# Single-op scalar steps on GpSimd, and a new order for the third weight matrix and the late row transposes in the setup stage

A Trainium2 kernel in raw Bass, reviewed for correctness before it was run.

## The reference

~~~python
import numpy as np
import jax
import jax.numpy as jnp
def _softmax(x, axis=-1):
    return jax.nn.softmax(x, axis=axis)
def _gelu(x):
    return jax.nn.gelu(x, approximate=True)
def _silu(x):
    return jax.nn.silu(x)
def _sigmoid(x):
    return jax.nn.sigmoid(x)
def _layernorm(x, axis=-1, eps=1e-05):
    m = jnp.mean(x, axis=axis, keepdims=True)
    v = jnp.var(x, axis=axis, keepdims=True)
    return (x - m) / jnp.sqrt(v + eps)
def _scatter_add(tgt, idx, src, axis=0):
    return tgt.at[idx].add(src)
def _segment_sum(src, seg, n):
    return jax.ops.segment_sum(src, seg, n)
kernel_name = 'mk_vit_tower_d1_tok_img4096_r4_139fcb'
def setup_inputs(seed: int=0):
    np.random.seed(seed)
    _w = jnp.asarray
    def _rec_inputs():
        import jax
        import jax.numpy as jnp
        _rk = jax.random.key(seed)
        x = -0.00348982 + 0.707501 * jax.random.normal(jax.random.fold_in(_rk, 1), (16, 128, 64, 2), jnp.float32)
        return x
    x = _rec_inputs()
    def _L0_tok_setup():
        import jax, jax.numpy as jnp
        import numpy as np
        H, N, S, CH, LEN = (128, 64, 128, 1, 1024)
        def _s4d_kernel(log_dt, C, B, inv_A_real, A_imag, L):
            dt = jnp.exp(log_dt)
            Cc = C[..., 0] + 1j * C[..., 1]
            Bc = B[..., 0] + 1j * B[..., 1]
            A = -jnp.exp(inv_A_real) + 1j * A_imag
            rep = H // A.shape[0]
            A = jnp.tile(A, (rep, 1))
            Bc = jnp.tile(Bc, (rep, 1))
            dtA = A * dt[:, None]
            Cc = Bc[None, :, :] * Cc
            Cc = Cc * (jnp.exp(dtA) - 1.0) / A
            ell = jnp.arange(L, dtype=jnp.float32)
            V = jnp.exp(dtA[:, :, None] * ell)
            K = 2.0 * jnp.einsum('chn,hnl->chl', Cc, V).real
            return K.astype(jnp.float32)
        key = jax.random.key(seed)
        k1, k2 = jax.random.split(key, 2)
        log_dt = jax.random.uniform(k1, (H,), minval=float(np.log(0.001)), maxval=float(np.log(0.1))).astype(jnp.float32)
        inv_A_real = jnp.full((S, N), float(np.log(0.5)), dtype=jnp.float32)
        A_imag = jnp.tile((np.pi * jnp.arange(N, dtype=jnp.float32))[None, :], (S, 1))
        B = jnp.stack([jnp.ones((S, N), jnp.float32), jnp.zeros((S, N), jnp.float32)], axis=-1)
        C = (jax.random.normal(k2, (CH, H, N, 2)) * 0.5 ** 0.5).astype(jnp.float32)
        return {'log_dt': log_dt, 'C': C, 'B': B, 'inv_A_real': inv_A_real, 'A_imag': A_imag, 'L': LEN}
    _L0_tok_all = _L0_tok_setup()
    _L0_tok_in = {k: v for k, v in _L0_tok_all.items() if k in ('log_dt', 'B', 'inv_A_real', 'A_imag')}
    del _L0_tok_all
    def _L0_attn_setup():
        import jax, jax.numpy as jnp
        import numpy as np
        NEG_INF = -1e+30
        def rotary_pos_emb(x):
            B, T, H, D = x.shape
            exponents = (jnp.arange(0, D, 2)[:D // 2] // D).astype(jnp.float32)
            freqs = 1.0 / jnp.power(jnp.float32(1000.0), exponents)
            theta = jnp.arange(T, dtype=jnp.float32)[:, None] * freqs[None, :]
            cos = jnp.cos(theta)[None, :, None, :]
            sin = jnp.sin(theta)[None, :, None, :]
            xr = x.astype(jnp.float32).reshape(B, T, H, D // 2, 2)
            x0, x1 = (xr[..., 0], xr[..., 1])
            out = jnp.stack([x0 * cos - x1 * sin, x0 * sin + x1 * cos], axis=-1)
            return out.reshape(B, T, H, D).astype(x.dtype)
        def attention_fwd(x, wq, wk, wv, wo, n_heads=32):
            B, T, C = x.shape
            hd = C // n_heads
            xq = (x @ wq.T).reshape(B, T, n_heads, hd)
            xk = (x @ wk.T).reshape(B, T, n_heads, hd)
            xv = (x @ wv.T).reshape(B, T, n_heads, hd)
            xq = rotary_pos_emb(xq)
            xk = rotary_pos_emb(xk)
            scale = hd ** (-0.5)
            scores = jnp.einsum('bqhd,bkhd->bhqk', xq, xk) * scale
            causal = jnp.tril(jnp.ones((T, T), dtype=bool))
            scores = jnp.where(causal[None, None], scores, NEG_INF)
            probs = jax.nn.softmax(scores.astype(jnp.float32), axis=-1).astype(xq.dtype)
            out = jnp.einsum('bhqk,bkhd->bqhd', probs, xv).reshape(B, T, C)
            return out @ wo.T
        key = jax.random.key(seed)
        ks = jax.random.split(key, 5)
        B, T, C = (2, 512, 1024)
        s = 0.02
        return {'x': jax.random.normal(ks[0], (B, T, C), jnp.float32), 'wq': jax.random.normal(ks[1], (C, C), jnp.float32) * s, 'wk': jax.random.normal(ks[2], (C, C), jnp.float32) * s, 'wv': jax.random.normal(ks[3], (C, C), jnp.float32) * s, 'wo': jax.random.normal(ks[4], (C, C), jnp.float32) * s}
    _L0_attn_all = _L0_attn_setup()
    _L0_attn_in = {k: v for k, v in _L0_attn_all.items() if k in ('wq', 'wk', 'wv', 'wo')}
    del _L0_attn_all
    def _L0_ffn_setup():
        import jax, jax.numpy as jnp
        import numpy as np
        B, S, K, N = (4, 512, 1024, 1024)
        QMAX = 127.0
        key = jax.random.key(seed)
        k1, k2, k3, k4 = jax.random.split(key, 4)
        inp = jax.random.normal(k1, (B, S, K), dtype=jnp.float32)
        qweight_t = jax.random.randint(k2, (K, N), -127, 128, dtype=jnp.int8)
        wscale = jax.random.uniform(k3, (N,), dtype=jnp.float32, minval=0.001, maxval=0.02)
        bias = jax.random.normal(k4, (N,), dtype=jnp.float32)
        return {'inp': inp, 'qweight_t': qweight_t, 'wscale': wscale, 'bias': bias}
    _L0_ffn_all = _L0_ffn_setup()
    _L0_ffn_in = {k: v for k, v in _L0_ffn_all.items() if k in ('qweight_t', 'wscale', 'bias')}
    del _L0_ffn_all
    return {'x': x, 'L0_tok_log_dt': _L0_tok_in['log_dt'], 'L0_tok_B': _L0_tok_in['B'], 'L0_tok_inv_A_real': _L0_tok_in['inv_A_real'], 'L0_tok_A_imag': _L0_tok_in['A_imag'], 'L0_attn_wq': _L0_attn_in['wq'], 'L0_attn_wk': _L0_attn_in['wk'], 'L0_attn_wv': _L0_attn_in['wv'], 'L0_attn_wo': _L0_attn_in['wo'], 'L0_ffn_qweight_t': _L0_ffn_in['qweight_t'], 'L0_ffn_wscale': _L0_ffn_in['wscale'], 'L0_ffn_bias': _L0_ffn_in['bias']}
def reference(x, L0_tok_log_dt, L0_tok_B, L0_tok_inv_A_real, L0_tok_A_imag, L0_attn_wq, L0_attn_wk, L0_attn_wv, L0_attn_wo, L0_ffn_qweight_t, L0_ffn_wscale, L0_ffn_bias):
    import jax
    import jax.numpy as jnp
    def _L0_tok_ref(log_dt, C, B, inv_A_real, A_imag, L):
        import jax, jax.numpy as jnp
        import numpy as np
        H, N, S, CH, LEN = (128, 64, 128, 1, 1024)
        def _s4d_kernel(log_dt, C, B, inv_A_real, A_imag, L):
            dt = jnp.exp(log_dt)
            Cc = C[..., 0] + 1j * C[..., 1]
            Bc = B[..., 0] + 1j * B[..., 1]
            A = -jnp.exp(inv_A_real) + 1j * A_imag
            rep = H // A.shape[0]
            A = jnp.tile(A, (rep, 1))
            Bc = jnp.tile(Bc, (rep, 1))
            dtA = A * dt[:, None]
            Cc = Bc[None, :, :] * Cc
            Cc = Cc * (jnp.exp(dtA) - 1.0) / A
            ell = jnp.arange(L, dtype=jnp.float32)
            V = jnp.exp(dtA[:, :, None] * ell)
            K = 2.0 * jnp.einsum('chn,hnl->chl', Cc, V).real
            return K.astype(jnp.float32)
        return _s4d_kernel(log_dt, C, B, inv_A_real, A_imag, L)
    def _L0_attn_ref(x, wq, wk, wv, wo):
        import jax, jax.numpy as jnp
        import numpy as np
        NEG_INF = -1e+30
        def rotary_pos_emb(x):
            B, T, H, D = x.shape
            exponents = (jnp.arange(0, D, 2)[:D // 2] // D).astype(jnp.float32)
            freqs = 1.0 / jnp.power(jnp.float32(1000.0), exponents)
            theta = jnp.arange(T, dtype=jnp.float32)[:, None] * freqs[None, :]
            cos = jnp.cos(theta)[None, :, None, :]
            sin = jnp.sin(theta)[None, :, None, :]
            xr = x.astype(jnp.float32).reshape(B, T, H, D // 2, 2)
            x0, x1 = (xr[..., 0], xr[..., 1])
            out = jnp.stack([x0 * cos - x1 * sin, x0 * sin + x1 * cos], axis=-1)
            return out.reshape(B, T, H, D).astype(x.dtype)
        def attention_fwd(x, wq, wk, wv, wo, n_heads=32):
            B, T, C = x.shape
            hd = C // n_heads
            xq = (x @ wq.T).reshape(B, T, n_heads, hd)
            xk = (x @ wk.T).reshape(B, T, n_heads, hd)
            xv = (x @ wv.T).reshape(B, T, n_heads, hd)
            xq = rotary_pos_emb(xq)
            xk = rotary_pos_emb(xk)
            scale = hd ** (-0.5)
            scores = jnp.einsum('bqhd,bkhd->bhqk', xq, xk) * scale
            causal = jnp.tril(jnp.ones((T, T), dtype=bool))
            scores = jnp.where(causal[None, None], scores, NEG_INF)
            probs = jax.nn.softmax(scores.astype(jnp.float32), axis=-1).astype(xq.dtype)
            out = jnp.einsum('bhqk,bkhd->bqhd', probs, xv).reshape(B, T, C)
            return out @ wo.T
        return attention_fwd(x, wq, wk, wv, wo)
    def _L0_ffn_ref(inp, qweight_t, wscale, bias):
        import jax, jax.numpy as jnp
        import numpy as np
        B, S, K, N = (4, 512, 1024, 1024)
        QMAX = 127.0
        Bb, Ss, Kk = inp.shape
        x = inp.reshape(Bb * Ss, Kk)
        amax = jnp.max(jnp.abs(x), axis=1, keepdims=True)
        iscale = amax / QMAX
        q = jnp.clip(jnp.round(x / jnp.maximum(iscale, 1e-12)), -QMAX, QMAX).astype(jnp.int8)
        d = jnp.matmul(q, qweight_t, preferred_element_type=jnp.int32)
        out = d.astype(jnp.float32) * iscale * wscale[None, :] + bias[None, :]
        return out.reshape(Bb, Ss, -1)
    h = _L0_tok_ref(L0_tok_log_dt, x, L0_tok_B, L0_tok_inv_A_real, L0_tok_A_imag, 1024)
    h = h + _L0_attn_ref(_layernorm(h, axis=-1), L0_attn_wq, L0_attn_wk, L0_attn_wv, L0_attn_wo)
    h = h + _L0_ffn_ref(_layernorm(h, axis=-1), L0_ffn_qweight_t, L0_ffn_wscale, L0_ffn_bias)
    return h
_drawn_inputs = setup_inputs
def setup_inputs(seed=0):
    import zlib
    import numpy as np
    out = dict(_drawn_inputs(seed))
    spreads = {'L0_tok_inv_A_real': (-0.6931471824645996, 0.2)}
    factors = {}
    for name, (base, spread) in spreads.items():
        noise = np.random.default_rng([zlib.crc32(name.encode()), seed]).standard_normal(out[name].shape)
        drawn = base * np.exp(spread * noise) if base else spread * noise
        out[name] = jnp.asarray(drawn.astype(out[name].dtype))
    for name, factor in factors.items():
        out[name] = (out[name] * factor).astype(out[name].dtype)
    return out
~~~

## The kernel before

This version passed the check below.

Parts that the change does not touch are left out, as marked.

~~~python
from contextlib import ExitStack
import concourse.bass as bass
from concourse import mybir
F32 = mybir.dt.float32
F16 = mybir.dt.float16
BF16 = mybir.dt.bfloat16
I32 = mybir.dt.int32
I8 = mybir.dt.int8
ALU = mybir.AluOpType
ACT = mybir.ActivationFunctionType
AX_X = mybir.AxisListType.X
P = 128
TWO_PI = 6.283185307179586
LOG2E = 1.4426950408889634
LN2_HI, LN2_LO = 0.693145751953125, 1.42860682030941723e-06
PI2_HI, PI2_MID, PI2_LO = 6.28125, 0.0019350051879882812, 3.0199159819567e-07
ROUND = 12582912.0
SIN_SCALE = 6.2831850
EPS = 1e-5
ROOT_STEPS = 6
MASKED = -1e30
X_SCALE = 256.0
W_TOP = 16384.0
P_SCALE = 16384.0
V_SHIFT = 2.0 ** -11
C_IDENT, C_MASK, C_COS, C_SIN, C_QUARTER, C_QBIAS, C_POWER, C_EPS, C_3HALVES, C_STEP, C_COLS = (
    0, 128, 256, 257, 258, 259, 260, 261, 262, 263, 391)
def times(pool, out, x, factor):
    return pool.tensor_scalar(out, x, factor, 0.0, ALU.mult, ALU.add)
def plus(pool, out, x, term):
    return pool.tensor_scalar(out, x, term, 1.0, ALU.add, ALU.mult)
def fused(eng, chain, out, in0, scalar, in1, op0, op1, between=None):
    between = out if between is None else between
    chain((times if op0 == ALU.mult else plus)(eng, between, in0, scalar))
    chain(eng.tensor_tensor(out, between, in1, op1))
def exp_steps(eng, chain, x, k, r, p, two_k, k_int):
    chain(eng.tensor_scalar(k, x, LOG2E, ROUND, ALU.mult, ALU.add))
    chain(eng.tensor_scalar(k, k, ROUND, -126.0, ALU.subtract, ALU.max))
    chain(eng.tensor_scalar(k, k, 127.0, None, ALU.min))
    fused(eng, chain, r, k, -LN2_HI, x, ALU.mult, ALU.add)
    fused(eng, chain, r, k, -LN2_LO, r, ALU.mult, ALU.add, between=p)
    chain(eng.tensor_scalar(r, r, -0.35, 0.35, ALU.max, ALU.min))
    chain(times(eng, p, r, 1.0 / 5040))
    for c in (1.0 / 720, 1.0 / 120, 1.0 / 24, 1.0 / 6, 0.5, 1.0):
        fused(eng, chain, p, p, c, r, ALU.add, ALU.mult)
    chain(eng.tensor_scalar(k, k, 127.0, 8388608.0, ALU.add, ALU.mult))
    chain(eng.tensor_copy(k_int, k))
    chain(eng.tensor_copy(two_k, k_int.bitcast(F32)))
def vit_block(nc, x, log_dt, B, inv_A_real, A_imag, wq, wk, wv, wo, w8, wscale, bias, consts, out):
    NB, H, N, _ = x.shape
    L = out.shape[2]
    NA = L // P
    HALF = L // 2
    HEADS, HD = 32, 32
    WAVES = HEADS // 4
    HC = 8
    NCH = H // HC
    assert (NB * NA, H, 2 * N, HEADS * HD) == (P, P, P, L)
    k_dram = nc.dram_tensor("k_dram", (NB * NA, H, P), F32, kind="Internal").ap()
    with ExitStack() as ctx:
        def sb(name, shape, dt=F32, c=ctx):
            return c.enter_context(nc.sbuf_tensor(name, shape, dt))
        def sem(name):
            return ctx.enter_context(nc.semaphore(name))
# ... lines 65 to 80 left out
        def part_of(space, start, *dims):
# ... lines 82 to 84 left out
            t = space[:, start:start + size]
            names = "abcd"[:len(dims)]
            if len(dims) > 1:
                t = t.rearrange(f"p ({' '.join(names)}) -> p {' '.join(names)}", **{c: d for c, d in zip(names[1:], dims[1:])})
            return t, start + size
        w_in = [[sem(f"w_in{place}{j}") for j in range(NA)] for place in range(2)]
        chain_w = sem("chain_w")
# ... lines 92 to 95 left out
        def tile_in(m, j):
            return w_in[m % 2][j]
        def tile_arrived(eng, m, j):
            eng.wait_ge(tile_in(m, j), 16 * (m // 2 + 1))
        TURNS = 2 * NA
        def turn_of(g):
            m, t = divmod(g, TURNS)
            return m, t // NA, t % NA
        def weights_turned(pe, bank, tiles, g):
            m, hf, k = turn_of(g)
# ... lines 106 to 116 left out
        def weights_low(dve, bank, g):
            m, hf, k = turn_of(g)
            dve.wait_ge(wt_high, g + 1)
            dve.scalar_tensor_tensor(out=wl[:, m, k, hf * HALF:(hf + 1) * HALF],
                                     in0=bank.rearrange("p j c -> p (j c)"), scalar=wscl[:, m:m + 1],
                                     in1=wh[:, m, k, hf * HALF:(hf + 1) * HALF],
                                     op0=ALU.mult, op1=ALU.subtract).then_inc(wt_taken, 1)
        def tile_largest(dve, m, mx, tile, j):
            tile_arrived(dve, m, j)
            return dve.tensor_reduce(mx[:, j:j + 1], tile, AX_X, ALU.max, apply_absolute_value=True)
        def tiles_largest(dve, m, top, mx):
            dve.tensor_reduce(top, mx, AX_X, ALU.max).then_inc(max_rdy, 1)
# ... lines 129 to 131 left out
        def power(dve, chain, m, allmx):
            dve.wait_ge(all_rdy, m + 1)
            chain(dve.tensor_scalar(allmx, allmx, 1e-30, None, ALU.max))
            chain(dve.tensor_scalar(allmx.bitcast(I32), allmx.bitcast(I32), 0x7F800000, None, ALU.bitwise_and))
            chain(dve.reciprocal(wscl[:, m:m + 1], allmx))
            chain(dve.tensor_scalar(unscale[:, m:m + 1], allmx, 1.0 / W_TOP, None, ALU.mult))
            dve.tensor_scalar(wscl[:, m:m + 1], wscl[:, m:m + 1], W_TOP, None, ALU.mult).then_inc(scale_rdy, 1)
            dve.wait_ge(scale_rdy, m + 1)
        with ExitStack() as s12:
            def tb(name, shape, dt=F32, c=s12):
                return c.enter_context(nc.sbuf_tensor(name, shape, dt))
# ... lines 143 to 150 left out
            NT = 2 + 2 * NA + 2 * NB
            groups = [(g, g + 4) for g in range(0, 2 * NB, 4)] + [(2 * NB, 2 * NB + 2)]
            groups += [(g, g + 4) for g in range(2 * NB + 2, NT, 4)]
            X_GROUPS = 2 * NB // 4
            with ExitStack() as s1:
                params_in, x_in = sem("params_in"), sem("x_in")
                chain_s, dup_rdy, uw_rdy = sem("chain_s"), sem("dup_rdy"), sem("uw_rdy")
                small_act, small_rdy = sem("small_act"), sem("small_rdy")
                tr_full, tr_taken = sem("tr_full"), sem("tr_taken")
                wi = tb("wi", [P, N + 1], I32, s1)
                WB = 4
                w1, at = part_of(spare[0], 0, 24, N)
                ang1, at = part_of(spare[0], at, 2, NA, N)
                k1, at = part_of(spare[0], at, 2, NA, N)
                mg1, at = part_of(spare[0], at, NA, N)
                g1, at = part_of(spare[1], 0, 2, NA, N)
                t1, at = part_of(spare[1], at, NA, N)
# ... lines 168 to 173 left out
                def tile(m, j):
                    return tiles1[j // 4][:, j % 4] if m == 1 else nat[:, j]
                xd, _ = part_of(wh[:, 1].rearrange("p k n -> p (k n)").bitcast(F32), 0, 2, NB, N, 2)
                ps_t = s1.enter_context(nc.psum_tensor("ps_t", [P, 4, 4, P], F32))
                ps_w = s1.enter_context(nc.psum_tensor("ps_w", [P, WB, 4, P], F32))
                def source(t):
                    if t < 2 * NB:
                        both_rows = xd[:, t // NB, t % NB]
                    elif t < 2 * NB + 2:
                        both_rows = fr[:, t - 2 * NB]
                    else:
                        t -= 2 * NB + 2
                        both_rows = uw[:, t // NA, t % NA]
                    return both_rows.rearrange("p n r -> p (n r)")
                block = s1.enter_context(nc.Block())
                @block.sync
# ... lines 190 to 199 left out
                                sp.wait_ge(max_rdy, 1)
                                sp.wait_ge(wt_full, NA * (j // 4 + 1))
                            sp.dma_start(tile(m, j), mats[m][j * P:(j + 1) * P, :]).then_inc(tile_in(m, j), 16)
                        if m == 0:
                            sp.dma_start(xn, x.rearrange("c h n r -> h c n r")).then_inc(x_in, 16)
                @block.gpsimd
                def _(pool):
                    n = [0]
                    def chain(ins):
                        n[0] += 1
                        ins.then_inc(chain_s, 1)
                        pool.wait_ge(chain_s, n[0])
                    def s(i):
                        return w1[:, i, :]
                    pool.wait_ge(params_in, 64)
                    bb = par[:, 1:3].rearrange("p r n -> p (r n)").rearrange("p (n r) -> p n r", r=2)
                    exp_steps(pool, chain, *(ex[:, c] for c in range(5)), wi[:])
                    fused(pool, chain, ex[:, 5], ex[:, 3], 1.0, ex[:, 4], ALU.add, ALU.mult)
                    er, dt, ai = ex[:, 5, 0:N], ex[:, 5, N:N + 1], par[:, 0]
                    over_partitions(pool, 0, allmxs[:, 0:1], tops[:, 0:1])
                    chain(pool.tensor_scalar(s(5), er, dt, -1.0, ALU.mult, ALU.mult))
                    chain(times(pool, s(6), ai, dt))
                    decay = s(5)
                    chain(pool.tensor_scalar(s(7), s(6), 1.0 / TWO_PI, ROUND, ALU.mult, ALU.add))
                    chain(plus(pool, s(7), s(7), -ROUND))
                    for part in (PI2_HI, PI2_MID, PI2_LO):
                        fused(pool, chain, s(6), s(7), -part, s(6), ALU.mult, ALU.add, between=s(0))
                    chain(times(pool, s(8), s(6), 1.0 / TWO_PI))
                    frac = s(8)
                    for row in range(2):
                        pool.tensor_copy(fr[:, 0, :, row], frac)
                        pool.tensor_copy(fr[:, 1, :, row], decay)
                    exp_steps(pool, chain, decay, s(0), s(1), s(2), s(3), wi[:, 0:N])
                    fused(pool, chain, s(9), s(2), 1.0, s(3), ALU.add, ALU.mult)
                    chain(pool.tensor_tensor(s(10), s(2), s(3), ALU.mult))
                    fused(pool, chain, s(10), s(3), -1.0, s(10), ALU.add, ALU.add, between=s(1))
                    over_partitions(pool, 1, allmxs[:, 1:2], tops[:, 1:2])
                    chain(plus(pool, s(11), frac, ROUND))
                    chain(plus(pool, s(11), s(11), -ROUND))
                    chain(pool.tensor_tensor(s(12), frac, s(11), ALU.subtract))
                    chain(times(pool, s(13), frac, 0.5))
                    chain(times(pool, s(14), frac, float(P)))
                    chain(plus(pool, s(15), s(14), ROUND))
                    chain(plus(pool, s(15), s(15), -ROUND))
                    chain(pool.tensor_tensor(s(14), s(14), s(15), ALU.subtract))
                    for a in range(NA):
                        times(pool, ang1[:, 0, a], s(14), float(a))
                        pool.tensor_scalar(ang1[:, 1, a], s(14), float(a), 0.25, ALU.mult, ALU.add)
                        last = times(pool, mg1[:, a], decay, float(P * a))
                    chain(last)
                    chain(pool.tensor_scalar(k1, ang1, ROUND, ROUND, ALU.add, ALU.subtract))
                    pool.tensor_tensor(ang1, ang1, k1, ALU.subtract).then_inc(small_rdy, 1)
                    over_partitions(pool, 2, allmxs[:, 2:3], tops[:, 2:3])
                    chain(pool.tensor_tensor(s(0), er, er, ALU.mult))
                    chain(pool.tensor_tensor(s(1), ai, ai, ALU.mult))
                    chain(pool.tensor_tensor(s(20), s(0), s(1), ALU.add))
                    pool.wait_ge(small_act, 4)
                    chain(pool.tensor_tensor(s(16), s(13), s(13), ALU.mult))
                    chain(pool.tensor_tensor(s(16), s(16), s(9), ALU.mult))
                    fused(pool, chain, s(16), s(16), -2.0, s(10), ALU.mult, ALU.add)
                    chain(pool.tensor_tensor(s(17), s(12), s(9), ALU.mult))
                    chain(pool.tensor_tensor(s(0), s(16), bb[:, :, 0], ALU.mult))
                    chain(pool.tensor_tensor(s(1), s(17), bb[:, :, 1], ALU.mult))
                    chain(pool.tensor_tensor(s(18), s(0), s(1), ALU.subtract))
                    chain(pool.tensor_tensor(s(0), s(16), bb[:, :, 1], ALU.mult))
                    chain(pool.tensor_tensor(s(1), s(17), bb[:, :, 0], ALU.mult))
                    chain(pool.tensor_tensor(s(19), s(0), s(1), ALU.add))
                    chain(pool.tensor_tensor(s(0), s(18), er, ALU.mult))
                    chain(pool.tensor_tensor(s(1), s(19), ai, ALU.mult))
                    chain(pool.tensor_tensor(s(21), s(1), s(0), ALU.subtract))
                    chain(pool.tensor_tensor(s(0), s(19), er, ALU.mult))
                    chain(pool.tensor_tensor(s(1), s(18), ai, ALU.mult))
                    pool.tensor_tensor(s(22), s(1), s(0), ALU.add).then_inc(small_rdy, 1)
                @block.vector
                def _(dve):
                    n = [0]
                    def chain(ins):
                        n[0] += 1
                        ins.then_inc(chain_w, 1)
                        dve.wait_ge(chain_w, n[0])
                    def largest(m, part=range(NA)):
                        for j in part:
                            last = tile_largest(dve, m, mx[:, m], tile(m, j), j)
                        if NA - 1 in part:
                            chain(last)
                            tiles_largest(dve, m, tops[:, m:m + 1], mx[:, m])
                    def scale(m):
                        power(dve, chain, m, allmxs[:, m:m + 1])
                    def low(m, part=range(TURNS)):
                        for t in part:
                            g = TURNS * m + t
                            weights_low(dve, ps_w[:, g % WB], g)
                    def factors():
                        dve.wait_ge(small_rdy, 2)
                        chain(dve.reciprocal(w1[:, 20], w1[:, 20]))
                        chain(dve.tensor_tensor(w1[:, 21], w1[:, 21], w1[:, 20], ALU.mult))
# ... lines 296 to 299 left out
                        for r in range(2):
                            last = dve.tensor_tensor(g1[:, r], ang1[:, 1 - r], mg1, ALU.mult)
                        chain(last)
                        dve.tensor_tensor(t1, g1[:, 0], dr, ALU.mult)
                        dve.tensor_tensor(k1[:, 0], g1[:, 1], dim, ALU.mult)
                        dve.tensor_tensor(mg1, g1[:, 0], dim, ALU.mult)
                        chain(dve.tensor_tensor(k1[:, 1], g1[:, 1], dr, ALU.mult))
                        dve.tensor_tensor(t1, t1, k1[:, 0], ALU.subtract)
                        chain(dve.tensor_tensor(mg1, mg1, k1[:, 1], ALU.add))
                        dve.tensor_scalar(uw[:, 0, :, :, 0], t1, 2.0, None, ALU.mult).then_inc(uw_rdy, 1)
                        dve.tensor_scalar(uw[:, 0, :, :, 1], mg1, -2.0, None, ALU.mult).then_inc(uw_rdy, 1)
                        dve.tensor_scalar(uw[:, 1, :, :, 0], mg1, -2.0, None, ALU.mult).then_inc(uw_rdy, 1)
                        dve.tensor_scalar(uw[:, 1, :, :, 1], t1, -2.0, None, ALU.mult).then_inc(uw_rdy, 1)
                    largest(0)
                    scale(0)
                    low(0)
                    largest(1)
                    largest(2, range(2))
                    scale(1)
                    largest(2, range(2, NA))
                    low(1)
                    scale(2)
                    low(2, range(4))
                    factors()
                    low(2, range(4, TURNS))
                    dve.wait_ge(consts_in, 16)
                    dve.tensor_copy(identb[:], ident)
                @block.scalar
                def _(act):
                    def into_rows(g):
                        a, b = groups[g]
                        act.wait_ge(tr_full, g + 1)
                        act.activation(rows[:, a:b], ps_t[:, g % 4, 0:b - a], ACT.Copy).then_inc(tr_taken, 1)
                    def matrix_high(m, part=range(TURNS)):
                        act.wait_ge(scale_rdy, m + 1)
                        for t in part:
                            g = TURNS * m + t
                            weights_high(act, ps_w[:, g % WB], g)
                    matrix_high(0)
                    act.wait_ge(x_in, 16)
                    for part in range(2):
                        for row in range(2):
                            act.activation(xd[:, part, :, :, row], xn[:, :, :, part], ACT.Copy).then_inc(dup_rdy, 1)
                    for g in range(X_GROUPS):
                        into_rows(g)
                    matrix_high(1, range(8))
                    act.wait_ge(small_rdy, 1)
                    act.activation(w1[:, 12], w1[:, 12], ACT.Sin, scale=SIN_SCALE).then_inc(small_act, 1)
                    act.activation(w1[:, 13], w1[:, 13], ACT.Sin, scale=SIN_SCALE).then_inc(small_act, 1)
                    act.activation(ang1, ang1, ACT.Sin, scale=SIN_SCALE).then_inc(small_act, 1)
                    act.activation(mg1, mg1, ACT.Exp).then_inc(small_act, 1)
                    matrix_high(1, range(8, TURNS))
                    matrix_high(2, range(8))
                    for g in range(X_GROUPS, len(groups)):
                        into_rows(g)
                    matrix_high(2, range(8, TURNS))
                @block.tensor
                def _(pe):
                    def row_group(g):
                        a, b = groups[g]
                        if g >= 4:
                            pe.wait_ge(tr_taken, g - 3)
                        for t in range(a, b):
                            last = pe.transpose(ps_t[:, g % 4, t - a], source(t), ident)
                        last.then_inc(tr_full, 1)
                    pe.wait_ge(consts_in, 16)
                    for g in range(3 * TURNS):
                        if g == TURNS:
                            pe.wait_ge(dup_rdy, 4)
                            for group in range(X_GROUPS):
                                row_group(group)
                        if g == 2 * TURNS + 8:
                            pe.wait_ge(uw_rdy, 4)
                            for group in range(X_GROUPS, len(groups)):
                                row_group(group)
                        if g >= WB:
                            pe.wait_ge(wt_taken, g - WB + 1)
                        weights_turned(pe, ps_w[:, g % WB], [tile(turn_of(g)[0], j) for j in range(NA)], g)
            with ExitStack() as s2:
                turn_rdy, expo_rdy = sem("turn_rdy"), sem("expo_rdy")
                ang_rdy, rnd_rdy, sin_rdy = sem("ang_rdy"), sem("rnd_rdy"), sem("sin_rdy")
                mag_rdy, f2_rdy = sem("mag_rdy"), sem("f2_rdy")
                f1a_rdy, f1b_rdy = sem("f1a_rdy"), sem("f1b_rdy")
                k_full, k_taken = sem("k_full"), sem("k_taken")
                k_stored = [sem("k_stored0"), sem("k_stored1")]
                step_in = sem("step_in")
                GP = HC // 4
                QUAD = 4
                tiles = nat[:].rearrange("p j c -> p (j c)")
                mags, _ = part_of(spare[0], 0, QUAD, HC, P)
                mags2, at = part_of(tiles, 0, QUAD, HC, P)
                angs, _ = part_of(spare[1], 0, 4, HC, P)
                angs2, at = part_of(tiles, at, 3, HC, P)
                rnd, at = part_of(tiles, at, HC, P)
                f1a, at = part_of(spare[2], 0, 2, HC, NB, NA)
                f1b, at = part_of(spare[2], at, 2, HC, NB, NA)
                ANGS, AHEAD = 7, 5
                step_row = tb("step_row", [P, P], F32, s2)
                steps = step_row[:]
                kst = tb("kst", [P, 2, 4, P], F32, s2)
                ps_k = s2.enter_context(nc.psum_tensor("ps_k", [P, 8, 4, P], F32))
                def mag(q):
                    return mags[:, q % QUAD] if q % (2 * QUAD) < QUAD else mags2[:, q % QUAD]
                def ang(q):
                    q %= ANGS
                    return angs[:, q] if q < 4 else angs2[:, q - 4]
                def hs(q):
                    return slice(q * HC, (q + 1) * HC)
                block = s2.enter_context(nc.Block())
                @block.sync
# ... lines 410 to 417 left out
                def _(pool):
                    pool.wait_ge(step_in, 16)
                    def turns(q):
                        if q >= ANGS:
                            pool.wait_ge(f2_rdy, q - ANGS + 1)
                        pool.tensor_tensor(ang(q), steps.unsqueeze(1).to_broadcast([P, HC, P]),
                                           frac_row[:, hs(q)].unsqueeze(2).to_broadcast([P, HC, P]),
                                           ALU.mult).then_inc(turn_rdy, 1)
                    for q in range(AHEAD):
                        turns(q)
# ... lines 428 to 436 left out
                def _(dve):
                    def angles(q):
                        dve.wait_ge(turn_rdy, q + 1)
                        if q >= 1:
                            dve.wait_ge(ang_rdy, q)
                        a = ang(q)
                        dve.tensor_scalar(rnd, a, quarter, ROUND, ALU.add, ALU.add).then_inc(rnd_rdy, 1)
                        dve.wait_ge(rnd_rdy, q + 1)
                        dve.scalar_tensor_tensor(out=a, in0=rnd, scalar=ROUND, in1=a,
                                                 op0=ALU.subtract, op1=ALU.subtract).then_inc(ang_rdy, 1)
                    def first(q):
                        if q >= 2:
# ... lines 449 to 513 left out
        xth, xtl = sb("xth", [P, NA, P], F16), sb("xtl", [P, NA, P], F16)
        qr, kr = sb("qr", [P, L]), sb("kr", [P, L])
        qt, kt = sb("qt", [P, 2, NA, P], F16), sb("kt", [P, 2, NA, P], F16)
        vh = sb("vh", [P, HEADS, HD + 1], F16)
        vl = sb("vl", [P, HEADS, HD], F16)
        pr = sb("pr", [P, 2, 4, P])
        pt = sb("pt", [P, 2, 2, 4, P], F16)
        o = sb("o", [P, HEADS, HD])
        ot = sb("ot", [P, 2, NA, P], F16)
        q8 = ot[:, 0].bitcast(BF16)
        q8t = ot[:, 1].bitcast(BF16)
        wsc, bia = sb("wsc", [P, L]), sb("bia", [P, L])
        negmax = sb("negmax", [P, 2, 4])
        rden = sb("rden", [P, 2, 4])
        coef = sb("coef", [P, 5])
        st = sb("st", [P, 2, 20])
        quant = sb("quant", [P, 3])
        pj = ctx.enter_context(nc.psum_tensor("pj", [P, 2, HALF], F32))
        sc = ctx.enter_context(nc.psum_tensor("sc", [P, 2, 4, P], F32))
        ptp = ctx.enter_context(nc.psum_tensor("ptp", [P, 2, 4, P], F32))
        ops = ctx.enter_context(nc.psum_tensor("ops", [P, 2, 4, P], F32))
        rows_in, ready3, coef_rdy = sem("rows_in"), sem("ready3"), sem("coef_rdy")
        kl_in, h_in, stored = sem("kl_in"), sem("h_in"), sem("stored")
        dch, pch = sem("dch"), sem("pch")
        stats_rdy, root_rdy = [sem("stats1"), sem("stats2")], [sem("root1"), sem("root2")]
        sum1, sum2 = sem("sum1"), sem("sum2")
        masked, den_rdy = sem("masked"), sem("den_rdy")
        x_rdy, x_full, x_high, x_low = sem("x_rdy"), sem("x_full"), sem("x_high"), sem("x_low")
        q_full, q_sin, q_rot = sem("q_full"), sem("q_sin"), sem("q_rot")
        k_full3, k_sin, k_rot = sem("k_full3"), sem("k_sin"), sem("k_rot")
        v_full, v_high, v_low = sem("v_full"), sem("v_high"), sem("v_low")
        qt_full, qt_high, qt_low = sem("qt_full"), sem("qt_high"), sem("qt_low")
        kt_full, kt_high, kt_low = sem("kt_full"), sem("kt_high"), sem("kt_low")
        s_full, max_taken, p_rdy = sem("s_full"), sem("max_taken"), sem("p_rdy")
        pt_full, pt_high, pt_low = sem("pt_full"), sem("pt_high"), sem("pt_low")
        pv_full, o_normed = sem("pv_full"), sem("o_normed")
        o_full, o_high, o_low = sem("o_full"), sem("o_high"), sem("o_low")
        op_full, op_taken = sem("op_full"), sem("op_taken")
        x2_rdy, hbias_rdy, q8_rdy = sem("x2_rdy"), sem("hbias_rdy"), sem("q8_rdy")
        q8_full, q8_taken = sem("q8_full"), sem("q8_taken")
        f_full, f_taken, out_rdy = sem("f_full"), sem("f_taken"), sem("out_rdy")
        def need(eng, s, value):
            if not isinstance(value, int) or value > 0:
                eng.wait_ge(s, value)
        def head(w, j):
            return 16 * (w // 4) + 4 * j + w % 4
        def hs_(t, hf):
            return t[:, hf * HALF:(hf + 1) * HALF]
        k_rows = k_dram.rearrange("(c a) h s -> c h a s", a=NA)
        def batch_of(ap, b):
            return ap[b] if isinstance(b, int) else ap[bass.ds(b, 1)].rearrange("o h a s -> (o h) a s")
        def out_of(b):
            return out[b] if isinstance(b, int) else out[bass.ds(b, 1)].rearrange("o h l -> (o h) l")
        wo_tiles = [hb[:], tmp[:], pr[:].rearrange("p b j t -> p (b j t)"), pt[:].rearrange("p b r j t -> p (b r j t)").bitcast(F32),
                    o[:].rearrange("p h d -> p (h d)"), ot[:].rearrange("p r k t -> p (r k t)").bitcast(F32), wsc[:], bia[:]]
        w8_words = [wo_tiles[j].bitcast(I32).rearrange("p (k c) -> p k c", c=L // 4) for j in (0, 1)]
        w8_in, w8_rdy, chain_o = sem("w8_in"), sem("w8_rdy"), sem("chain_o")
        O_TURNS = range(3 * TURNS, 4 * TURNS)
        o_mx, o_top, o_all = rden[:].rearrange("p w j -> p (w j)"), negmax[:, 0, 0:1], negmax[:, 1, 0:1]
        def turns_after(n):
            return O_TURNS[5 * (n - 2):5 * (n - 1)] if n >= 2 else ()
        def o_bank(g):
            return (ops, sc)[g // 2 % 2][:, g % 2]
        block = ctx.enter_context(nc.Block())
        @block.sync
        def _(sp):
# ... lines 580 to 591 left out
            load_kernel(1)
            sp.wait_ge(wt_full, 4 * TURNS)
            for n, words in enumerate(w8_words):
                sp.dma_start(words, w8.rearrange("(k p) n -> p k n", p=P)[:, 4 * n:4 * n + 4]).then_inc(w8_in, 16)
            sp.dma_start(wsc[:], wscale.rearrange("(o n) -> o n", o=1).to_broadcast([P, L])).then_inc(rows_in, 16)
            sp.dma_start(bia[:], bias.rearrange("(o n) -> o n", o=1).to_broadcast([P, L])).then_inc(rows_in, 16)
            def iteration(i, prev=True, after=True):
                if after:
# ... lines 600 to 612 left out
        def _(pool):
            def add_bias(b):
                pool.wait_ge(x2_rdy, b + 1)
                pool.tensor_tensor(hb[:], hb[:], bia[:], ALU.add).then_inc(hbias_rdy, 1)
            def inverse_root(b, which):
                pool.wait_ge(stats_rdy[which], b + 1)
# ... lines 619 to 636 left out
            for n, words in enumerate(w8_words):
                pool.tensor_copy(wf[:, 4 * n:4 * n + 4].rearrange("p k n -> p (k n)"),
                                 words.rearrange("p k c -> p (k c)").bitcast(I8)).then_inc(w8_rdy, 1)
            pool.wait_ge(rows_in, 32)
            def iteration(i, prev=True, after=True):
                if prev:
# ... lines 643 to 654 left out
        def _(dve):
# ... lines 656 to 681 left out
            def quantise(b):
                linked(dve.tensor_scalar(quant[:, 1:2], quant[:, 0:1], 1.0 / 127.0, None, ALU.mult), 5 * b + 2)
                linked(dve.tensor_scalar(quant[:, 2:3], quant[:, 1:2], 1e-12, None, ALU.max), 5 * b + 3)
                linked(dve.reciprocal(quant[:, 2:3], quant[:, 2:3]), 5 * b + 4)
                dve.tensor_scalar(tmp[:], tmp[:], quant[:, 2:3], ROUND, ALU.mult, ALU.add).then_inc(dch, 1)
            def rounded(b):
                dve.wait_ge(dch, 5 * b + 5)
                dve.tensor_scalar(q8.rearrange("p k t -> p (k t)"), tmp[:], ROUND, None, ALU.subtract).then_inc(q8_rdy, 1)
            def low_part(b, hf, bank, high_done, psum_scale, high, low, done):
                dve.wait_ge(high_done, 2 * b + hf + 1)
                ks = slice(4 * hf, 4 * hf + 4)
                dve.scalar_tensor_tensor(out=low[:, ks], in0=bank[:, hf], scalar=psum_scale,
                                         in1=high[:, ks], op0=ALU.mult, op1=ALU.subtract).then_inc(done, 1)
            def values_low(b, hf):
                dve.wait_ge(v_high, 2 * b + hf + 1)
                hh = slice(16 * hf, 16 * hf + 16)
                dve.scalar_tensor_tensor(out=vl[:, hh], in0=pj[:, hf].rearrange("p (j d) -> p j d", d=HD), scalar=V_SHIFT / X_SCALE,
                                         in1=vh[:, hh, 0:HD], op0=ALU.mult, op1=ALU.subtract).then_inc(v_low, 1)
            def probabilities_low(i, w):
                dve.wait_ge(pt_high, WAVES * i + w + 1)
                dve.scalar_tensor_tensor(out=pt[:, w % 2, 1], in0=ptp[:, w % 2], scalar=P_SCALE, in1=pt[:, w % 2, 0],
                                         op0=ALU.mult, op1=ALU.subtract).then_inc(pt_low, 1)
            def rotate(b, hf, sin_done, c, dst, done):
                dve.wait_ge(sin_done, 2 * b + hf + 1)
# ... lines 706 to 708 left out
                dve.scalar_tensor_tensor(out=d3[:, :, 1], in0=s3[:, :, 1], scalar=c, in1=t3[:, :, 0],
                                         op0=ALU.mult, op1=ALU.add).then_inc(done, 1)
            def add_mask(i, w):
                dve.wait_ge(s_full, WAVES * i + w + 1)
                s4 = sc[:, w % 2]
                dve.tensor_tensor(s4, s4, mask.unsqueeze(1).to_broadcast([P, 4, P]), ALU.add).then_inc(masked, 1)
            def maxima(i, w):
                dve.wait_ge(masked, WAVES * i + w + 1)
# ... lines 717 to 734 left out
            def residual(b, hf):
# ... lines 736 to 738 left out
                dve.scalar_tensor_tensor(out=hs_(hb, hf), in0=pj[:, hf], scalar=coef[:, 4:5], in1=hs_(hb, hf),
                                         op0=ALU.mult, op1=ALU.add).then_inc(op_taken, 1)
            for m, sc_ in ((0, HD ** -0.5 / X_SCALE), (1, 1.0 / X_SCALE)):
                for r, t in enumerate((cosine, sine)):
                    dve.tensor_scalar(coef[:, 2 * m + r:2 * m + r + 1], t, unscale[:, m:m + 1], sc_,
                                      ALU.mult, ALU.mult).then_inc(coef_rdy, 1)
            dve.memset(vh[:, :, HD:HD + 1], 1.0).then_inc(coef_rdy, 1)
            dve.wait_ge(coef_rdy, 5)
            queries = (q_sin, coef[:, 0:1], qr, q_rot)
            keys = (k_sin, coef[:, 2:3], kr, k_rot)
# ... lines 749 to 770 left out
            dve.tensor_scalar(coef[:, 4:5], unscale[:, 2:3], unscale[:, 3:4], 1.0 / V_SHIFT,
                              ALU.mult, ALU.mult).then_inc(coef_rdy, 1)
            dve.wait_ge(coef_rdy, 6)
            kernel_statistics(1)
            for n in range(2, 6):
# ... lines 776 to 783 left out
            for b, parts in ((0, qt_parts), (0, kt_parts), (1, x_parts)):
                for hf in range(2):
                    low_part(b, hf, *parts)
            dve.wait_ge(rows_in, 32)
            def iteration(i, prev=True, nxt=True, after=True):
                for step in range(WAVES + 2):
# ... lines 790 to 854 left out
        def _(act):
# ... lines 856 to 891 left out
            o_parts = (ops, o_full, 1.0, ot[:, 0], o_high)
            act.wait_ge(coef_rdy, 5)
            for hf in range(2):
                high_part(0, hf, *x_parts)
# ... lines 896 to 938 left out
        def _(pe):
            def transposes(src, hf, bank, full):
                for k in range(4):
                    last = pe.transpose(bank[:, hf, k], src[:, 4 * hf + k], ident)
                last.then_inc(full, 1)
            def products(m, hf, high, low, full, parts=range(3)):
                hx = slice(hf * HALF, (hf + 1) * HALF)
                todo = [(k, a, w) for k in range(NA) for a, w in ((high, wh), (high, wl), (low, wh))]
# ... lines 947 to 995 left out
            for m, full, taken in ((0, q_full, None), (1, k_full3, q_rot), (2, v_full, k_rot)):
                for hf in range(2):
# ... lines 998 to 1000 left out
                    for g in turns_after(2 * m + hf):
                        pe.wait_ge(wt_taken, g - 3)
                        weights_turned(pe, o_bank(g), wo_tiles, g)
            pe.wait_ge(wt_taken, 4 * TURNS)
            for hf in range(2):
                transposes(q3, hf, sc, qt_full)
# ... lines 1007 to 1102 left out
_INS = ["x", "L0_tok_log_dt", "L0_tok_B", "L0_tok_inv_A_real", "L0_tok_A_imag", "L0_attn_wq", "L0_attn_wk",
        "L0_attn_wv", "L0_attn_wo", "L0_ffn_qweight_t", "L0_ffn_wscale", "L0_ffn_bias"]
def kernel(**inputs):
# ... lines 1106 to 1111 left out
    for name in _INS:
# ... lines 1113 to 1116 left out
        args.append(nc.dram_tensor(f"in_{name}", a.shape, _mybir.dt.from_np(a.dtype), kind="ExternalInput").ap())
# ... lines 1118 to 1129 left out
    args.append(nc.dram_tensor("in_consts", cst.shape, _mybir.dt.float32, kind="ExternalInput").ap())
    args.append(nc.dram_tensor("out", (16, 128, 1024), _mybir.dt.float32, kind="ExternalOutput").ap())
# ... lines 1132 to 1135 left out
~~~

## The change

The change drops the helpers `times` and `plus`, which padded each scalar step with a neutral second operation, and issues one-op `tensor_scalar` instructions instead. It also re-orders the first stage so that weight matrices 1 and 2 are each turned in one unbroken run. The transposes of `fr` and `uw` move behind that run on TensorE, with the `fr` group released early by `small_rdy` and the `uw` groups by `uw_rdy`. DVE does twelve of the sixteen low parts of matrix 2 before computing the factors, and two unused semaphores are removed.

~~~diff
--- before.py
+++ after.py
@@ -24,24 +24,20 @@
 P_SCALE = 16384.0
 V_SHIFT = 2.0 ** -11
 C_IDENT, C_MASK, C_COS, C_SIN, C_QUARTER, C_QBIAS, C_POWER, C_EPS, C_3HALVES, C_STEP, C_COLS = (
     0, 128, 256, 257, 258, 259, 260, 261, 262, 263, 391)
-def times(pool, out, x, factor):
-    return pool.tensor_scalar(out, x, factor, 0.0, ALU.mult, ALU.add)
-def plus(pool, out, x, term):
-    return pool.tensor_scalar(out, x, term, 1.0, ALU.add, ALU.mult)
 def fused(eng, chain, out, in0, scalar, in1, op0, op1, between=None):
     between = out if between is None else between
-    chain((times if op0 == ALU.mult else plus)(eng, between, in0, scalar))
+    chain(eng.tensor_scalar(between, in0, scalar, None, op0))
     chain(eng.tensor_tensor(out, between, in1, op1))
 def exp_steps(eng, chain, x, k, r, p, two_k, k_int):
     chain(eng.tensor_scalar(k, x, LOG2E, ROUND, ALU.mult, ALU.add))
     chain(eng.tensor_scalar(k, k, ROUND, -126.0, ALU.subtract, ALU.max))
     chain(eng.tensor_scalar(k, k, 127.0, None, ALU.min))
     fused(eng, chain, r, k, -LN2_HI, x, ALU.mult, ALU.add)
     fused(eng, chain, r, k, -LN2_LO, r, ALU.mult, ALU.add, between=p)
     chain(eng.tensor_scalar(r, r, -0.35, 0.35, ALU.max, ALU.min))
-    chain(times(eng, p, r, 1.0 / 5040))
+    chain(eng.tensor_scalar(p, r, 1.0 / 5040, None, ALU.mult))
     for c in (1.0 / 720, 1.0 / 120, 1.0 / 24, 1.0 / 6, 0.5, 1.0):
         fused(eng, chain, p, p, c, r, ALU.add, ALU.mult)
     chain(eng.tensor_scalar(k, k, 127.0, 8388608.0, ALU.add, ALU.mult))
     chain(eng.tensor_copy(k_int, k))
@@ -217,15 +213,15 @@
                     fused(pool, chain, ex[:, 5], ex[:, 3], 1.0, ex[:, 4], ALU.add, ALU.mult)
                     er, dt, ai = ex[:, 5, 0:N], ex[:, 5, N:N + 1], par[:, 0]
                     over_partitions(pool, 0, allmxs[:, 0:1], tops[:, 0:1])
                     chain(pool.tensor_scalar(s(5), er, dt, -1.0, ALU.mult, ALU.mult))
-                    chain(times(pool, s(6), ai, dt))
+                    chain(pool.tensor_scalar(s(6), ai, dt, None, ALU.mult))
                     decay = s(5)
                     chain(pool.tensor_scalar(s(7), s(6), 1.0 / TWO_PI, ROUND, ALU.mult, ALU.add))
-                    chain(plus(pool, s(7), s(7), -ROUND))
+                    chain(pool.tensor_scalar(s(7), s(7), ROUND, None, ALU.subtract))
                     for part in (PI2_HI, PI2_MID, PI2_LO):
                         fused(pool, chain, s(6), s(7), -part, s(6), ALU.mult, ALU.add, between=s(0))
-                    chain(times(pool, s(8), s(6), 1.0 / TWO_PI))
+                    chain(pool.tensor_scalar(s(8), s(6), 1.0 / TWO_PI, None, ALU.mult))
                     frac = s(8)
                     for row in range(2):
                         pool.tensor_copy(fr[:, 0, :, row], frac)
                         pool.tensor_copy(fr[:, 1, :, row], decay)
@@ -233,20 +229,20 @@
                     fused(pool, chain, s(9), s(2), 1.0, s(3), ALU.add, ALU.mult)
                     chain(pool.tensor_tensor(s(10), s(2), s(3), ALU.mult))
                     fused(pool, chain, s(10), s(3), -1.0, s(10), ALU.add, ALU.add, between=s(1))
                     over_partitions(pool, 1, allmxs[:, 1:2], tops[:, 1:2])
-                    chain(plus(pool, s(11), frac, ROUND))
-                    chain(plus(pool, s(11), s(11), -ROUND))
+                    chain(pool.tensor_scalar(s(11), frac, ROUND, None, ALU.add))
+                    chain(pool.tensor_scalar(s(11), s(11), ROUND, None, ALU.subtract))
                     chain(pool.tensor_tensor(s(12), frac, s(11), ALU.subtract))
-                    chain(times(pool, s(13), frac, 0.5))
-                    chain(times(pool, s(14), frac, float(P)))
-                    chain(plus(pool, s(15), s(14), ROUND))
-                    chain(plus(pool, s(15), s(15), -ROUND))
+                    chain(pool.tensor_scalar(s(13), frac, 0.5, None, ALU.mult))
+                    chain(pool.tensor_scalar(s(14), frac, float(P), None, ALU.mult))
+                    chain(pool.tensor_scalar(s(15), s(14), ROUND, None, ALU.add))
+                    chain(pool.tensor_scalar(s(15), s(15), ROUND, None, ALU.subtract))
                     chain(pool.tensor_tensor(s(14), s(14), s(15), ALU.subtract))
                     for a in range(NA):
-                        times(pool, ang1[:, 0, a], s(14), float(a))
+                        pool.tensor_scalar(ang1[:, 0, a], s(14), float(a), None, ALU.mult)
                         pool.tensor_scalar(ang1[:, 1, a], s(14), float(a), 0.25, ALU.mult, ALU.add)
-                        last = times(pool, mg1[:, a], decay, float(P * a))
+                        last = pool.tensor_scalar(mg1[:, a], decay, float(P * a), None, ALU.mult)
                     chain(last)
                     chain(pool.tensor_scalar(k1, ang1, ROUND, ROUND, ALU.add, ALU.subtract))
                     pool.tensor_tensor(ang1, ang1, k1, ALU.subtract).then_inc(small_rdy, 1)
                     over_partitions(pool, 2, allmxs[:, 2:3], tops[:, 2:3])
@@ -318,42 +314,39 @@
                     scale(1)
                     largest(2, range(2, NA))
                     low(1)
                     scale(2)
-                    low(2, range(4))
+                    low(2, range(12))
                     factors()
-                    low(2, range(4, TURNS))
+                    low(2, range(12, TURNS))
                     dve.wait_ge(consts_in, 16)
                     dve.tensor_copy(identb[:], ident)
                 @block.scalar
                 def _(act):
                     def into_rows(g):
                         a, b = groups[g]
                         act.wait_ge(tr_full, g + 1)
                         act.activation(rows[:, a:b], ps_t[:, g % 4, 0:b - a], ACT.Copy).then_inc(tr_taken, 1)
-                    def matrix_high(m, part=range(TURNS)):
+                    def matrix_high(m):
                         act.wait_ge(scale_rdy, m + 1)
-                        for t in part:
-                            g = TURNS * m + t
+                        for g in range(TURNS * m, TURNS * (m + 1)):
                             weights_high(act, ps_w[:, g % WB], g)
                     matrix_high(0)
                     act.wait_ge(x_in, 16)
                     for part in range(2):
                         for row in range(2):
                             act.activation(xd[:, part, :, :, row], xn[:, :, :, part], ACT.Copy).then_inc(dup_rdy, 1)
                     for g in range(X_GROUPS):
                         into_rows(g)
-                    matrix_high(1, range(8))
+                    matrix_high(1)
                     act.wait_ge(small_rdy, 1)
                     act.activation(w1[:, 12], w1[:, 12], ACT.Sin, scale=SIN_SCALE).then_inc(small_act, 1)
                     act.activation(w1[:, 13], w1[:, 13], ACT.Sin, scale=SIN_SCALE).then_inc(small_act, 1)
                     act.activation(ang1, ang1, ACT.Sin, scale=SIN_SCALE).then_inc(small_act, 1)
                     act.activation(mg1, mg1, ACT.Exp).then_inc(small_act, 1)
-                    matrix_high(1, range(8, TURNS))
-                    matrix_high(2, range(8))
+                    matrix_high(2)
                     for g in range(X_GROUPS, len(groups)):
                         into_rows(g)
-                    matrix_high(2, range(8, TURNS))
                 @block.tensor
                 def _(pe):
                     def row_group(g):
                         a, b = groups[g]
@@ -367,17 +360,18 @@
                         if g == TURNS:
                             pe.wait_ge(dup_rdy, 4)
                             for group in range(X_GROUPS):
                                 row_group(group)
-                        if g == 2 * TURNS + 8:
-                            pe.wait_ge(uw_rdy, 4)
-                            for group in range(X_GROUPS, len(groups)):
-                                row_group(group)
                         if g >= WB:
                             pe.wait_ge(wt_taken, g - WB + 1)
                         weights_turned(pe, ps_w[:, g % WB], [tile(turn_of(g)[0], j) for j in range(NA)], g)
+                    pe.wait_ge(small_rdy, 1)
+                    for g in range(X_GROUPS, len(groups)):
+                        if g == X_GROUPS + 1:
+                            pe.wait_ge(uw_rdy, 4)
+                        row_group(g)
             with ExitStack() as s2:
-                turn_rdy, expo_rdy = sem("turn_rdy"), sem("expo_rdy")
+                turn_rdy = sem("turn_rdy")
                 ang_rdy, rnd_rdy, sin_rdy = sem("ang_rdy"), sem("rnd_rdy"), sem("sin_rdy")
                 mag_rdy, f2_rdy = sem("mag_rdy"), sem("f2_rdy")
                 f1a_rdy, f1b_rdy = sem("f1a_rdy"), sem("f1b_rdy")
                 k_full, k_taken = sem("k_full"), sem("k_taken")
@@ -531,9 +525,9 @@
         pj = ctx.enter_context(nc.psum_tensor("pj", [P, 2, HALF], F32))
         sc = ctx.enter_context(nc.psum_tensor("sc", [P, 2, 4, P], F32))
         ptp = ctx.enter_context(nc.psum_tensor("ptp", [P, 2, 4, P], F32))
         ops = ctx.enter_context(nc.psum_tensor("ops", [P, 2, 4, P], F32))
-        rows_in, ready3, coef_rdy = sem("rows_in"), sem("ready3"), sem("coef_rdy")
+        rows_in, coef_rdy = sem("rows_in"), sem("coef_rdy")
         kl_in, h_in, stored = sem("kl_in"), sem("h_in"), sem("stored")
         dch, pch = sem("dch"), sem("pch")
         stats_rdy, root_rdy = [sem("stats1"), sem("stats2")], [sem("root1"), sem("root2")]
         sum1, sum2 = sem("sum1"), sem("sum2")
~~~

## The check

The check is the build for the chip, then a run in the instruction-level simulator with its race detector on. The run must end, and the outputs must be finite and agree with the reference within bounds. The ways it can end:

A. it passes
B. a data race: two accesses to the same memory (SBUF, PSUM or DRAM) that nothing orders, a PSUM bank conflict among them
C. a semaphore race: a wait that different increments can meet, or an increment or clear that is not ordered with a wait and can change what the wait sees
D. deadlock or hang: instructions wait on each other for ever, whether the build finds the cycle, the simulator stops, or the run times out
E. NaN or inf turns up in an output or on the way
F. wrong values: finite, but they differ from the reference by more than the check allows
G. a read of memory that was never written or still holds another tile's data, or an access out of bounds
H. the build refuses the kernel: no space, an operand or instruction that the hardware rules do not allow, or a check of the builder such as low-precision accumulation
I. the chip stops the program with an error

## The review, before the run

The sizes are NA=8, NB=16, TURNS=16, WB=4 and X_GROUPS=8. NT=50 gives 13 groups: 0–7 are `xd`, 8 is (32,34), and 9–12 cover 34–49.

**Deadlock, the main risk of the re-ordering.**
- PE at turn g needs `wt_taken >= g - 3`, so the last turn, g=47, needs 44.
- `low(2, range(12))` covers g=32..43 and brings `wt_taken` to exactly 44. PE can therefore finish its loop even while DVE sits in `factors()`. A smaller count would still drain, because `factors()` does not wait on PE.
- `factors()` waits for `small_rdy` 2. Pool gives that after `small_act` 4, and ACT issues its four activations before `matrix_high(2)`.
- ACT reaches those activations after `matrix_high(1)`, which needs DVE's `low(1)`, which needs `scale(1)` and so Pool's second `over_partitions`. Pool waits on nothing from ACT before `small_act`.
- `small_rdy` 1 precedes `over_partitions(pool, 2, ...)`. `scale(2)` follows `low(1)`, so `matrix_high(2)` gets its `scale_rdy` 3.
- After the loop PE does groups 8–12 while ACT does `into_rows(8..12)`. Group 8 needs `tr_taken` 5, already met by groups 0–7; group 12 needs 9, which comes from ACT's copy of group 8. No cycle.

**`fr` read by PE.** Group 8 is t=32,33, and `source` maps both to `fr`. The four `pool.tensor_copy(fr...)` calls precede the `ang1` subtract that carries the first `small_rdy` increment, with many chained Pool instructions between. The old path through `uw_rdy` also relied on a later Pool increment covering these copies, so no new assumption enters.

**`uw` read by PE.** Group 9 is the first to reach `uw`, and `if g == X_GROUPS + 1` waits for all four increments there. Groups 10–12 follow in PE order.

**`small_rdy`.** Its two increments come from Pool in order. The waits for 1 (ACT, PE) and 2 (DVE) are monotone and unambiguous.

**PSUM.** `ps_t` and `ps_w` have four banks each. `row_group` still waits `tr_taken, g - 3` before reusing `g % 4`. Each `ps_w` bank is read by ACT and then by DVE behind `wt_high`, and is freed by `wt_taken`.

**Aliased SBUF.**
- `xd` lies in `wh[:, 1]`. ACT writes that region in `matrix_high(1)` only after `into_rows(7)` has seen `tr_full` 8, so PE has finished with it.
- `nat` still holds matrix 2 until g=47, and the next stage reuses it only after the block ends.
- The layout of `uw`, `fr` and `tiles1` is partly not shown. The old order already wrote parts of `wh[:, 2]` and `wl[:, 2]` unordered with reads of `uw`, so `uw` cannot overlap them there. The removed ordering is that later `wl[:, 2]` writes came after `factors()`. That matters if scratch sits there; the Pool scratch that is shown sits in `spare`, apart from `wi`, a tensor of its own.

**Instruction form.** Pool already ran a one-op form, `tensor_scalar(k, k, 127.0, None, ALU.min)`, through `exp_steps`. The pointer scalar `dt` was also already used on Pool. Neither form is new.

**Numerics.** Dropping `+ 0.0` and `* 1.0` changes at most the sign of a zero. `plus(..., -ROUND)` and subtracting `ROUND` are the same fp32 operation. `between` keeps the same intermediate rounding.

**Removed names.** `times`, `plus`, `expo_rdy` and `ready3` have no use left in the code shown. A leftover use in an unseen line, such as in `inverse_root`, would stop the build. That and the unseen scratch layout deserve the least trust.

Chances: A 91%, B 3%, C 1%, D 1%, E 0.5%, F 1%, G 0.5%, H 2%, I 0%.

Forecast: A

## The result

The version passed the check.

## Which parts matter

Each of these was run through the same check:

- the change without its part at lines 28 to 34 (from `def times(pool, out, x, factor):`) of the kernel before: passed the check
- the change without its part at lines 378 to 535 (from `with ExitStack() as s2:`) of the kernel before: deadlocked ("DeadlockException: Deadlock detected! / simulate(): machine quiescent with 10 timeline(s) still parked — deadlock: /   core 0 I-664: parked on SemWait { wait: SyncWait { sync_type: semaphore, id: 131, ant_name: Some("tr_full"), wait_mode: sem_ge_imm, wait_value: Some(9), wait_reg: None }, receive_overhead_ns: 8 }")

## Why

**The order of the three engines is what had to be right.** Matrix 2 and the late row groups now run in one order on PE and ACT, and DVE runs `factors()` between the low parts for g=43 and g=44.

- PE's last turn is g=47. `pe.wait_ge(wt_taken, g - WB + 1)` asks for 44 there.
- `low(2, range(12))` covers g=32 to 43 and brings `wt_taken` to 44, so PE can finish its turns while DVE is inside `factors()`.
- `factors()` waits for `small_rdy` 2. Pool signals that after `small_act` 4, and ACT's four activations stand before `matrix_high(2)`. Nothing in that chain waits for the late row groups.
- PE then runs groups 8 to 12 and ACT runs `into_rows` for the same groups. Group 12 needs `tr_taken` 9, which the copy of group 8 gives.

**The run with a part left out shows the pairing.** The part at lines 378 to 535 takes in the lines inserted ahead of `with ExitStack() as s2:`, which are PE's new loop over groups 8 to 12. The old loop inside the turns stayed deleted.

In code order, ACT's waiter is `act.wait_ge(tr_full, g + 1)` at g=8, after `matrix_high(2)`. The only calls of `row_group` left on PE stand earlier, at `g == TURNS`, for groups 0 to 7, so `tr_full` ends at 8. The message names `tr_full` with `wait_value: Some(9)`, which fits. No pending instruction holds the missing increment; it does not exist.

**Half-moved orders would also have closed cycles** (not run).

- If PE had kept the groups at `g == 2 * TURNS + 8`, it would wait for `uw_rdy` before turn 40. DVE would sit in `low` for g=40, ahead of the `factors()` that signals `uw_rdy`.
- If ACT had kept `into_rows` after eight turns of matrix 2, it would wait for group 8. PE would be stopped short of that group, waiting for low parts that need ACT's later turns.

**Reads of `uw`.** Group 9 is (34, 38), the first beyond `fr`, and `if g == X_GROUPS + 1` puts `pe.wait_ge(uw_rdy, 4)` before it. This wait matters, because PE may arrive while `factors()` is still writing. One group later, PE would read `uw` unordered with DVE (not run).

**Reads of `fr`.** `pe.wait_ge(small_rdy, 1)` stands ahead of group 8, and Pool's copies into `fr` precede the instruction with that increment. ACT also waits for `small_rdy` 1 before `matrix_high(2)`, and PE's turns from g=36 depend on ACT's first turn there. Dropping PE's own wait would therefore probably not open a race (not run).

**One-op scalar steps.** `x * f + 0.0` and `(x + t) * 1.0` keep the value except possibly the sign of a zero. The run that kept the old `times`, `plus` and two-op `fused`, with one-op steps elsewhere, also passed. Both forms are thus accepted and accurate enough in `fused`.

**Not settled.** No run isolates `range(12)`, the `uw_rdy` wait or the `fr` gate. The placement of some scratch is in lines left out; the pass shows no conflict there but not by what margin. Nothing shown measures the time gained.

## On a chip

The copies into `fr` carry no increment of their own and rely on a later Pool instruction's semaphore. The Trainium skill's "GPSIMD Engine Reference" says consecutive Pool instructions are no barrier between the Q7 cores, but that each core starts the next instruction only when it has finished its share of the last and that completion waits for all eight, so the order should hold, but no chip run is shown. The accuracy of the Sin and Exp results on silicon is likewise left open by a simulator pass.

## The review in hindsight

The forecast was right. The deciding step was the check that `factors()` waits for nothing from PE's matrix 2 turns or late groups. The count of `wt_taken`, 44 needed and 44 given, shows that PE need not stall behind `factors()`; as the review says, a smaller count would still drain. The trace of groups 8 to 12 against `into_rows` named the pairing that the deadlocked run later broke.

The worry about a leftover use of a removed name was closed by the build.

One real but small gap lies in the layout paragraph. It says "The removed ordering is that later `wl[:, 2]` writes came after `factors()`". The old `matrix_high(2, range(8, TURNS))` also stood after `into_rows`, so ACT's second column half of `wh[:, 2]` moved ahead of the late row copies too.

That could have been closed in part from the old version. Had `uw` covered first-half columns of `wh[:, 2]` or `wl[:, 2]`, it would have destroyed parts already written or raced with those for g=36 to 39. An overlay of whole rows was therefore already excluded.

## What to carry to other kernels

When work moves to another place in one engine's stream, check whether its partner in every other engine must move too, and count the semaphore's total again. Here a consumer left without its producer's loop stopped at `tr_full` 9 with only 8 increments in the code. When a producer loop runs ahead of a long step on another engine, compare the last slot wait with the increments issued before that step: a shortfall stalls the producer, and deadlocks if that step in turn waits for the stalled producer. Keep the data wait directly before the first group that reads the new data.
